# Retiming the second layer's feed-forward tail and the next input load in the shared step order

A Trainium2 kernel in raw Bass, reviewed for correctness before it was run.

## The reference

~~~python
import numpy as np
import jax
import jax.numpy as jnp
def _softmax(x, axis=-1):
    return jax.nn.softmax(x, axis=axis)
def _gelu(x):
    return jax.nn.gelu(x, approximate=True)
def _silu(x):
    return jax.nn.silu(x)
def _sigmoid(x):
    return jax.nn.sigmoid(x)
def _layernorm(x, axis=-1, eps=1e-05):
    m = jnp.mean(x, axis=axis, keepdims=True)
    v = jnp.var(x, axis=axis, keepdims=True)
    return (x - m) / jnp.sqrt(v + eps)
def _scatter_add(tgt, idx, src, axis=0):
    return tgt.at[idx].add(src)
def _segment_sum(src, seg, n):
    return jax.ops.segment_sum(src, seg, n)
kernel_name = 'mk_seq_preln_d2_jaxref_r4_dcb6ec'
def setup_inputs(seed: int=0):
    np.random.seed(seed)
    _w = jnp.asarray
    def _L0_attn_setup():
        import jax, jax.numpy as jnp
        import numpy as np
        B, T, D, H = (4, 512, 256, 16)
        HEAD_DIM = D // H
        LOCAL_WINDOW = 128
        def _rotate_half(t):
            t1, t2 = jnp.split(t, 2, axis=-1)
            return jnp.concatenate([-t2, t1], axis=-1)
        def _apply_rope(q, k):
            Tq, d = (q.shape[2], q.shape[3])
            half = d // 2
            theta = 1.0 / 10000.0 ** (jnp.arange(half, dtype=jnp.float32) / half)
            pos = jnp.arange(Tq, dtype=jnp.float32)
            freqs = pos[:, None] * theta[None, :]
            freqs = jnp.concatenate([freqs, freqs], axis=-1)
            cos = jnp.cos(freqs)[None, None]
            sin = jnp.sin(freqs)[None, None]
            q = q * cos + _rotate_half(q) * sin
            k = k * cos + _rotate_half(k) * sin
            return (q, k)
        key = jax.random.key(seed)
        k1, k2, k3 = jax.random.split(key, 3)
        x = jax.random.normal(k1, (B, T, D), dtype=jnp.float32)
        Wqkv = jax.random.normal(k2, (D, 3 * D), dtype=jnp.float32) * 0.02
        Wout = jax.random.normal(k3, (D, D), dtype=jnp.float32) * 0.02
        return {'x': x, 'Wqkv': Wqkv, 'Wout': Wout}
    _L0_attn_in = _L0_attn_setup()
    def _L0_ffn_setup():
        import jax, jax.numpy as jnp
        import numpy as np
        D, H, N, K = (256, 512, 8, 2)
        B, S = (4, 512)
        key = jax.random.key(seed)
        ks = jax.random.split(key, 4)
        x = jax.random.normal(ks[0], (B, S, D), dtype=jnp.float32)
        Wr = jax.random.normal(ks[1], (N, D), dtype=jnp.float32) / np.sqrt(D)
        br = jnp.zeros((N,), jnp.float32)
        Wl1 = jax.random.normal(ks[2], (N, D, 2 * H), dtype=jnp.float32) / np.sqrt(D)
        bl1 = jnp.zeros((N, 2 * H), jnp.float32)
        Wl2 = jax.random.normal(ks[3], (N, H, D), dtype=jnp.float32) / np.sqrt(H)
        bl2 = jnp.zeros((N, D), jnp.float32)
        biases_N = jnp.zeros((N,), jnp.float32)
        return {'x': x, 'Wr': Wr, 'br': br, 'Wl1': Wl1, 'bl1': bl1, 'Wl2': Wl2, 'bl2': bl2, 'biases_N': biases_N}
    _L0_ffn_in = _L0_ffn_setup()
    def _L1_attn_setup():
        import jax, jax.numpy as jnp
        import numpy as np
        import math
        NUM_HEADS = 16
        DIM = 256
        DH = DIM // NUM_HEADS
        THETA = 10000.0
        SCALE_BASE = 512.0
        def _rotate_half(x):
            x = x.reshape(*x.shape[:-1], -1, 2)
            x1, x2 = (x[..., 0], x[..., 1])
            return jnp.stack((-x2, x1), axis=-1).reshape(*x1.shape[:-1], -1)
        def _xpos_rotate(q, k):
            s = q.shape[2]
            t = jnp.arange(s, dtype=jnp.float32)
            inv_freq = 1.0 / THETA ** (jnp.arange(0, DH, 2, dtype=jnp.float32) / DH)
            freqs = t[:, None] * inv_freq[None, :]
            freqs = jnp.repeat(freqs, 2, axis=-1)
            cos, sin = (jnp.cos(freqs), jnp.sin(freqs))
            base = (jnp.arange(0, DH, 2, dtype=jnp.float32) + 0.4 * DH) / (1.4 * DH)
            power = (t - s // 2) / SCALE_BASE
            scale = base[None, :] ** power[:, None]
            scale = jnp.concatenate((scale, scale), axis=-1)
            q = q * cos * scale + _rotate_half(q) * sin * scale
            inv_scale = 1.0 / scale
            k = k * cos * inv_scale + _rotate_half(k) * sin * inv_scale
            return (q, k)
        key = jax.random.key(seed)
        ks = jax.random.split(key, 5)
        b, s = (2, 512)
        w_scale = DIM ** (-0.5)
        return {'x': jax.random.normal(ks[0], (b, s, DIM), jnp.float32), 'Wq': jax.random.normal(ks[1], (DIM, DIM), jnp.float32) * w_scale, 'bq': jnp.zeros((DIM,), jnp.float32), 'Wk': jax.random.normal(ks[2], (DIM, DIM), jnp.float32) * w_scale, 'bk': jnp.zeros((DIM,), jnp.float32), 'Wv': jax.random.normal(ks[3], (DIM, DIM), jnp.float32) * w_scale, 'bv': jnp.zeros((DIM,), jnp.float32), 'Wo': jax.random.normal(ks[4], (DIM, DIM), jnp.float32) * w_scale, 'bo': jnp.zeros((DIM,), jnp.float32)}
    _L1_attn_in = _L1_attn_setup()
    def _L1_ffn_setup():
        import jax, jax.numpy as jnp
        import numpy as np
        EPS = 1e-05
        @jax.custom_vjp
        def ste_quantize(w):
            scale = jnp.maximum(jnp.mean(jnp.abs(w)), EPS)
            return jnp.clip(jnp.round(w / scale), -1.0, 1.0)
        def _ste_fwd(w):
            return (ste_quantize(w), None)
        def _ste_bwd(_, g):
            return (g,)
        ste_quantize.defvjp(_ste_fwd, _ste_bwd)
        key = jax.random.key(seed)
        k1, k2 = jax.random.split(key)
        x = jax.random.normal(k1, (8, 2048, 256), dtype=jnp.float32)
        weight = jax.random.normal(k2, (256, 256), dtype=jnp.float32) * 0.02
        return {'x': x, 'weight': weight}
    _L1_ffn_in = _L1_ffn_setup()
    _d = {'L0_attn_x': _L0_attn_in['x'], 'L0_attn_Wqkv': _L0_attn_in['Wqkv'], 'L0_attn_Wout': _L0_attn_in['Wout'], 'L0_ffn_Wr': _L0_ffn_in['Wr'], 'L0_ffn_br': _L0_ffn_in['br'], 'L0_ffn_Wl1': _L0_ffn_in['Wl1'], 'L0_ffn_bl1': _L0_ffn_in['bl1'], 'L0_ffn_Wl2': _L0_ffn_in['Wl2'], 'L0_ffn_bl2': _L0_ffn_in['bl2'], 'L0_ffn_biases_N': _L0_ffn_in['biases_N'], 'L1_attn_Wq': _L1_attn_in['Wq'], 'L1_attn_bq': _L1_attn_in['bq'], 'L1_attn_Wk': _L1_attn_in['Wk'], 'L1_attn_bk': _L1_attn_in['bk'], 'L1_attn_Wv': _L1_attn_in['Wv'], 'L1_attn_bv': _L1_attn_in['bv'], 'L1_attn_Wo': _L1_attn_in['Wo'], 'L1_attn_bo': _L1_attn_in['bo'], 'L1_ffn_weight': _L1_ffn_in['weight']}
    _x0 = _d['L0_attn_x']
    _d['L0_attn_x'] = jax.random.normal(jax.random.fold_in(jax.random.key(seed), 1), (16, 512, 256), dtype=_x0.dtype)
    del _x0
    return _d
def reference(L0_attn_x, L0_attn_Wqkv, L0_attn_Wout, L0_ffn_Wr, L0_ffn_br, L0_ffn_Wl1, L0_ffn_bl1, L0_ffn_Wl2, L0_ffn_bl2, L0_ffn_biases_N, L1_attn_Wq, L1_attn_bq, L1_attn_Wk, L1_attn_bk, L1_attn_Wv, L1_attn_bv, L1_attn_Wo, L1_attn_bo, L1_ffn_weight):
    def _L0_attn_ref(x, Wqkv, Wout):
        import jax, jax.numpy as jnp
        import numpy as np
        B, T, D, H = (4, 512, 256, 16)
        HEAD_DIM = D // H
        LOCAL_WINDOW = 128
        def _rotate_half(t):
            t1, t2 = jnp.split(t, 2, axis=-1)
            return jnp.concatenate([-t2, t1], axis=-1)
        def _apply_rope(q, k):
            Tq, d = (q.shape[2], q.shape[3])
            half = d // 2
            theta = 1.0 / 10000.0 ** (jnp.arange(half, dtype=jnp.float32) / half)
            pos = jnp.arange(Tq, dtype=jnp.float32)
            freqs = pos[:, None] * theta[None, :]
            freqs = jnp.concatenate([freqs, freqs], axis=-1)
            cos = jnp.cos(freqs)[None, None]
            sin = jnp.sin(freqs)[None, None]
            q = q * cos + _rotate_half(q) * sin
            k = k * cos + _rotate_half(k) * sin
            return (q, k)
        Bx, Tx, C = x.shape
        h, d, w = (H, HEAD_DIM, LOCAL_WINDOW)
        qkv = x @ Wqkv
        q, k, v = jnp.split(qkv, 3, axis=-1)
        q = q.reshape(Bx, Tx, h, d).transpose(0, 2, 1, 3)
        k = k.reshape(Bx, Tx, h, d).transpose(0, 2, 1, 3)
        v = v.reshape(Bx, Tx, h, d).transpose(0, 2, 1, 3)
        q, k = _apply_rope(q, k)
        idx = jnp.arange(Tx)
        dist = idx[None, :] - idx[:, None]
        allowed = (dist <= 0) & (dist >= -(w - 1))
        scores = jnp.einsum('bhqd,bhkd->bhqk', q, k) / jnp.sqrt(jnp.float32(d))
        scores = jnp.where(allowed[None, None], scores, -jnp.inf)
        weights = jax.nn.softmax(scores, axis=-1)
        out = jnp.einsum('bhqk,bhkd->bhqd', weights, v)
        out = out.transpose(0, 2, 1, 3).reshape(Bx, Tx, C)
        return out @ Wout
    def _L0_ffn_ref(x, Wr, br, Wl1, bl1, Wl2, bl2, biases_N):
        import jax, jax.numpy as jnp
        import numpy as np
        D, H, N, K = (256, 512, 8, 2)
        B, S = (4, 512)
        Bb, Ss, Dd = x.shape
        scores_BSN = jnp.einsum('bsd,nd->bsn', x, Wr) + br
        w_BSN = jax.nn.softmax(scores_BSN, axis=-1)
        _, idx_BSK = jax.lax.top_k(scores_BSN + biases_N[None, None, :], K)
        val_BSK = jnp.take_along_axis(w_BSN, idx_BSK, axis=-1)
        val_BSK = val_BSK / jnp.sum(val_BSK, axis=-1, keepdims=True)
        M = Bb * Ss
        x_MD = x.reshape(M, Dd)
        idx_MK = idx_BSK.reshape(M, K)
        val_MK = val_BSK.reshape(M, K)
        h_NM2H = jnp.einsum('md,ndh->nmh', x_MD, Wl1) + bl1[:, None, :]
        a_NMH, b_NMH = (h_NM2H[..., :H], h_NM2H[..., H:])
        y_NMD = jnp.einsum('nmh,nhd->nmd', jax.nn.silu(a_NMH) * b_NMH, Wl2) + bl2[:, None, :]
        ew_MN = jnp.zeros((M, N), x.dtype)
        ew_MN = ew_MN.at[jnp.arange(M)[:, None], idx_MK].set(val_MK)
        y_MD = jnp.einsum('mn,nmd->md', ew_MN, y_NMD)
        return y_MD.reshape(Bb, Ss, Dd)
    def _L1_attn_ref(x, Wq, bq, Wk, bk, Wv, bv, Wo, bo):
        import jax, jax.numpy as jnp
        import numpy as np
        import math
        NUM_HEADS = 16
        DIM = 256
        DH = DIM // NUM_HEADS
        THETA = 10000.0
        SCALE_BASE = 512.0
        def _rotate_half(x):
            x = x.reshape(*x.shape[:-1], -1, 2)
            x1, x2 = (x[..., 0], x[..., 1])
            return jnp.stack((-x2, x1), axis=-1).reshape(*x1.shape[:-1], -1)
        def _xpos_rotate(q, k):
            s = q.shape[2]
            t = jnp.arange(s, dtype=jnp.float32)
            inv_freq = 1.0 / THETA ** (jnp.arange(0, DH, 2, dtype=jnp.float32) / DH)
            freqs = t[:, None] * inv_freq[None, :]
            freqs = jnp.repeat(freqs, 2, axis=-1)
            cos, sin = (jnp.cos(freqs), jnp.sin(freqs))
            base = (jnp.arange(0, DH, 2, dtype=jnp.float32) + 0.4 * DH) / (1.4 * DH)
            power = (t - s // 2) / SCALE_BASE
            scale = base[None, :] ** power[:, None]
            scale = jnp.concatenate((scale, scale), axis=-1)
            q = q * cos * scale + _rotate_half(q) * sin * scale
            inv_scale = 1.0 / scale
            k = k * cos * inv_scale + _rotate_half(k) * sin * inv_scale
            return (q, k)
        b, s, _ = x.shape
        def split_heads(t):
            return t.reshape(b, s, NUM_HEADS, DH).transpose(0, 2, 1, 3)
        q_mat = split_heads(x @ Wq.T + bq)
        k_mat = split_heads(x @ Wv.T + bv)
        v_mat = split_heads(x @ Wk.T + bk)
        q_mat, k_mat = _xpos_rotate(q_mat, k_mat)
        scores = jnp.einsum('bhqd,bhkd->bhqk', q_mat, k_mat) / math.sqrt(DH * NUM_HEADS)
        causal = jnp.tril(jnp.ones((s, s), dtype=bool))
        scores = jnp.where(causal[None, None], scores, -jnp.inf)
        weights = jax.nn.softmax(scores, axis=-1)
        inter = jnp.einsum('bhqk,bhkd->bhqd', weights, v_mat)
        inter = inter.transpose(0, 2, 1, 3).reshape(b, s, DIM)
        return inter @ Wo.T + bo
    def _L1_ffn_ref(x, weight):
        import jax, jax.numpy as jnp
        import numpy as np
        EPS = 1e-05
        @jax.custom_vjp
        def ste_quantize(w):
            scale = jnp.maximum(jnp.mean(jnp.abs(w)), EPS)
            return jnp.clip(jnp.round(w / scale), -1.0, 1.0)
        def _ste_fwd(w):
            return (ste_quantize(w), None)
        def _ste_bwd(_, g):
            return (g,)
        ste_quantize.defvjp(_ste_fwd, _ste_bwd)
        w_ternary = ste_quantize(weight)
        scale = jnp.maximum(jnp.mean(jnp.abs(weight)), EPS)
        return jnp.einsum('bsi,oi->bso', x, w_ternary * scale)
    x = L0_attn_x
    x = x + _L0_attn_ref(_layernorm(x, axis=-1), L0_attn_Wqkv, L0_attn_Wout)
    x = x + _L0_ffn_ref(_layernorm(x, axis=-1), L0_ffn_Wr, L0_ffn_br, L0_ffn_Wl1, L0_ffn_bl1, L0_ffn_Wl2, L0_ffn_bl2, L0_ffn_biases_N)
    x = x + _L1_attn_ref(_layernorm(x, axis=-1), L1_attn_Wq, L1_attn_bq, L1_attn_Wk, L1_attn_bk, L1_attn_Wv, L1_attn_bv, L1_attn_Wo, L1_attn_bo)
    x = x + _L1_ffn_ref(_layernorm(x, axis=-1), L1_ffn_weight)
    return x
_drawn_inputs = setup_inputs
def setup_inputs(seed=0):
    import zlib
    import numpy as np
    out = dict(_drawn_inputs(seed))
    spreads = {'L0_ffn_br': (0.0, 0.1),
     'L0_ffn_bl1': (0.0, 0.1),
     'L0_ffn_bl2': (0.0, 0.1),
     'L0_ffn_biases_N': (0.0, 0.1),
     'L1_attn_bq': (0.0, 2.0),
     'L1_attn_bk': (0.0, 0.1),
     'L1_attn_bv': (0.0, 2.0),
     'L1_attn_bo': (0.0, 0.1)}
    factors = {}
    for name, (base, spread) in spreads.items():
        noise = np.random.default_rng([zlib.crc32(name.encode()), seed]).standard_normal(out[name].shape)
        drawn = base * np.exp(spread * noise) if base else spread * noise
        out[name] = jnp.asarray(drawn.astype(out[name].dtype))
    for name, factor in factors.items():
        out[name] = (out[name] * factor).astype(out[name].dtype)
    return out
~~~

## The kernel before

This version passed the check below.

Parts that the change does not touch are left out, as marked.

~~~python
import numpy as np
import concourse.bass as bass
from concourse import mybir
from contextlib import ExitStack
F32 = mybir.dt.float32
F32R = mybir.dt.float32r
BF16 = mybir.dt.bfloat16
I32 = mybir.dt.int32
ALU = mybir.AluOpType
ACT = mybir.ActivationFunctionType
AX = mybir.AxisListType
B, T, D = 16, 512, 256
P = 128
NT = T // P
KC = D // P
H, DH = 16, 16
HG = 4
NG = H // HG
NE, FF = 8, 512
EPS = 1e-5
WINDOW = 128
MASKED = -1e30
STORED = (((0, 3), (0, 2), (0, 1)), ((0, 1), (0, 1), (0, 1), (1, 1), (1, 1), (2, 1)))
STORED_AT = ((0, 3, 5), (0, 1, 2, 3, 4, 5))
NR = 6
VW = DH + 1
RING = 4
ROWS = NR * DH
AUG = ROWS + 2
class Seq:
    def __init__(self, pair, c):
        self.pair, self.c = pair, c
    def __add__(self, n):
        return Seq(self.pair, self.c + n)
    @property
    def slot(self):
        return self.c % 2
    def index(self):
        return self.c if self.pair is None else self.pair * 2 + self.c
    def count(self, per_seq, n=0):
        rest = self.c * per_seq + n
        return max(rest, 0) if self.pair is None else self.pair * (2 * per_seq) + rest
    def slot_count(self, per_use):
        rest = (self.c // 2 + 1) * per_use
        return max(rest, 0) if self.pair is None else self.pair * per_use + rest
def fresh(engine):
    engine.get_value_cache().nocache = True
def bank_steps(first, width):
    out = []
    for b in range(NT):
        w = width(b)
        per = 512 // w
        out += [(b, h, per, first(b), w) for h in range(0, HG, per)]
    return out
def merged(lists):
    out = []
    for items in lists:
        out += items
    return [step for _, _, step in sorted((pos, n, step) for n, (pos, step) in enumerate(out))]
def counted(order, kinds):
    return {st: n for n, st in enumerate(st for st in order if st[0] in kinds)}
held = {}
def attention(nc, name, *args):
    held["attention"] = (name,) + args
def pipeline(nc, name, x_in, x_out, w_all, w_out, tables, biases, window, scale, consts, routed, mixed, ternary_w):
    ident_d, identb_d, masks_d = consts
    if window:
        s_steps = bank_steps(lambda b: max(0, b - 1) * P, lambda b: min(2, b + 1) * P)
        t_steps = bank_steps(lambda b: b * P, lambda b: min(2, NT - b) * P)
    else:
        s_steps = bank_steps(lambda b: 0, lambda b: (b + 1) * P)
        t_steps = bank_steps(lambda b: b * P, lambda b: (NT - b) * P)
    NSG = len(s_steps)
    NS = NSG * NG
    p_width = [w for b, h, per, q0, w in t_steps if h == 0]
    NTAB = tables.shape[0]
    parts_d = nc.dram_tensor(f"{name}_parts_dram", [2, 2, NR, 2, P, T], BF16, kind="Internal").ap()
    def main_steps(i):
        units = [(g, b) for g in range(NG) for b in range(NT)]
        t_of = {b: [k for k, st in enumerate(t_steps) if st[0] == b] for b in range(NT)}
        def scores(u):
            return [(t_steps[k][2] * t_steps[k][4] + 256, ("T", i, u[0], k)) for k in t_of[u[1]]]
        timed = scores(units[0])
        for n, u in enumerate(units):
            nxt = scores(units[n + 1]) if n + 1 < len(units) else []
            timed += nxt[:1] + [(4 * p_width[u[1]], ("PV", i) + u)] + nxt[1:]
        total, at, out = sum(c for c, _ in timed), 0, []
        for c, st in timed:
            out.append(((at + c / 2) / total, st))
            at += c
        return out
    def turn(i):
        s, m, o = i + 1, i + 2, i - 1
        out = []
        if 0 <= i < B:
            out += [(0.05, ("minus", i, 1, 0)), (0.19, ("minus", i, 1, 1))]
            main = main_steps(i)
            out += main
            done = {st[2]: pos for pos, st in main if st[0] == "PV" and st[3] == NT - 1}
            for g in range(NG):
                out.append((done[g] + 0.001, ("sums", i, g)))
                if g < NG - 1:
                    out += [(done[g] + 0.035, ("flip", i, g)), (done[g] + 0.055, ("scale", i, g))]
        if 0 <= o < B:
            out += [(0.02, ("flip", o, NG - 1)), (0.04, ("scale", o, NG - 1)), (0.08, ("back", o, 0)),
                    (0.105, ("back", o, 1)), (0.13, ("out", o, 0)), (0.15, ("out", o, 1)), (0.155, ("add", o, 0)),
                    (0.175, ("add", o, 1))]
            out += [(0.185 + 0.015 * t, ("stats2", o, t)) for t in range(NT)] + [(0.235, ("aggr2", o))]
            if routed:
                out += [(0.28 + 0.02 * t, ("norm2", o, t)) for t in range(NT)]
                out += [(0.18, ("y", o)), (0.54, ("turn2", o, 0)), (0.56, ("turn2", o, 1)), (0.64, ("score", o)),
                        (0.736, ("exp2", o)), (0.842, ("place", o))]
                out += [(0.70 + 0.0142 * k, ("gates", o, k)) for k in range(20)]
            else:
                out += [(0.255 + 0.015 * t, ("norm2", o, t)) for t in range(NT)]
                out += [(0.33, ("turn2", o, 0)), (0.345, ("turn2", o, 1)), (0.39, ("last", o, 0)), (0.405, ("last", o, 1)),
                        (0.42, ("final", o, 0)), (0.435, ("final", o, 1)), (0.44, ("y", o))]
        if routed and 0 <= i - 2 < B:
            out += [(0.20 + 0.055 * k, ("scatter", i - 2, k)) for k in range(2 * NT)]
        if routed:
            for j, at in ((2 * i, 0.14), (2 * i + 1, 0.40)):
                if 0 <= j < NE * NW // WCOLS:
                    out += [(at, ("fetch", j)), (at + 0.16, ("high", j)), (at + 0.17, ("rest", j)), (at + 0.20, ("keep", j))]
            if i == B:
                out.append((0.03, ("pads",)))
        if 0 <= s < B:
            lo, hi = 0.03, 0.97
            out += [(lo + (hi - lo) * (k + 0.5) / NS, ("S", s, k // NSG, k % NSG)) for k in range(NS)]
            out += [(0.01, ("v", s)), (0.035, ("vcopy", s, 0)), (0.055, ("vcopy", s, 1)), (0.575 if mixed else 0.505, ("minus", s, 0, 0)), (0.68, ("minus", s, 0, 1))]
        for n, back in ((m, 1), (m + 1, 0)):
            if not 0 <= n < B or n == m and m and not mixed:
                continue
            if mixed:
                steps = [(0.455, ("load", n)), (1.07, ("aggr", n))]
                for t in range(NT):
                    steps += [(0.60 + 0.02 * t, ("gather", n, 0, t)), (0.76 + 0.03 * t, ("mix", n, 0, t)),
                              (0.78 + 0.03 * t, ("gather", n, 1, t)), (0.91 + 0.025 * t, ("mix", n, 1, t)),
                              (1.0 + 0.015 * t, ("stats", n, t))]
            else:
                steps = [(0.55, ("load", n)), (0.88, ("aggr", n))] + [(0.80 + 0.02 * t, ("stats", n, t)) for t in range(NT)]
            out += [(at - back, st) for at, st in steps if n == 0 and back or n and int(at) == back]
        if biases and 0 <= m < B:
            out.append((0.70, ("shift", m)))
        if biases and m == 0:
            out.append((0.22, ("bias",)))
        if mixed and s == 0:
            out.append((0.0, ("quantise",)))
        if 0 <= m < B:
            out += [(0.12 + 0.015 * t if mixed else 0.125 + 0.015 * t, ("norm", m, t)) for t in range(NT)]
            out += [(0.205, ("turn", m, 0)), (0.22, ("turn", m, 1))]
            for a in range(2):
                p = 0.265 + 0.18 * a if mixed else 0.27 + 0.13 * a
                out += [(p, ("project", m, a)), (p + 0.04, ("rope", m, a, 0)), (p + 0.065, ("rope", m, a, 1)),
                        (p + 0.15, ("part", m, a, 0)), (p + 0.21, ("part", m, a, 1)), (p + 0.27, ("store", m, a))]
            out += [(0.72 + 0.04 * g, ("stack", m, g)) for g in range(NG - 1)] + [(1.0, ("stack", m, NG - 1))]
        return out
    order = []
    for i in range(-2, B + 2):
        order += merged([turn(i)])
    bank_use = counted([st for st in order if not (st[0] in ("turn", "out", "turn2", "last") and st[2])],
                       ("v", "turn", "project", "out", "turn2", "score", "last"))
    flip_use = counted([st for st in order if st[0] != "minus" or st[3]], ("flip", "back", "minus"))
    exps_before = {st: sum(other[0] == "T" for other in order[:n]) for n, st in enumerate(order) if st[0] == "scatter"}
    ctx = ExitStack()
    with ctx:
        def sb(n, shape, dt=F32):
            return ctx.enter_context(nc.sbuf_tensor(f"{name}_{n}", shape, dt))
        semaphores = []
        def give_back():
            nc.clear_and_free_semaphores(semaphores)
            nc.all_engine_barrier()
        ctx.callback(give_back)
        def sem(n):
            semaphores.append(nc.alloc_semaphore(name=f"{name}_{n}"))
            return semaphores[-1]
        bank = [ctx.enter_context(nc.psum_tensor(f"{name}_bank{i}", [P, 512], F32)) for i in range(8)]
        WB, SB_, TB_, PVB, TRB = bank[0:2], bank[2:4], bank[4:6], bank[6], bank[7]
        wh = sb("wh", [P, KC, 3 * D], F32R)
        wl = sb("wl", [P, KC, 3 * D], F32R)
        wo = sb("wo", [P, KC, D])
        tab = sb("tab", [P, NTAB, T])
        ident = sb("ident", [P, P])
        identb = sb("identb", [P, P], BF16)
        mask = sb("mask", [P, 2, 512], BF16)
        smask = sb("smask", [P, 512], BF16)
        junk = sb("junk", [P, 2, 512], BF16)
        if biases:
            bqk = sb("bqk", [P, 4])
            boa = sb("boa", [P, D])
        power = sb("power", [P, NT])
        xt = [sb(f"xt{i}", [P, NT, D]) for i in range(RING)]
        xn = sb("xn", [P, NT, D])
        stats, stats2 = (sb(f"stats{i}", [P, NT, 6]) for i in range(2))
        mv, mv2 = (sb(f"mv{i}", [P, NT, 2]) for i in range(2))
        ve, ve2 = (sb(f"ve{i}", [P, NT]) for i in range(2))
        rstd, rstd2 = (sb(f"rstd{i}", [P, NT]) for i in range(2))
        lean, lean2 = (sb(f"lean{i}", [P, NT]) for i in range(2))
        shift, shift2 = (sb(f"shift{i}", [P, NT]) for i in range(2))
        xh = sb("xh", [P, KC, T], F32R)
        xl = sb("xl", [P, KC, T], F32R)
        rt = sb("rt", [P, 4, T])
        qk = sb("qk", [P, 2, 2, T])
        parts = sb("parts", [P, 2, 3, 2, T], BF16)
        qst = [sb(f"qst{i}", [AUG, H, T], BF16) for i in range(2)]
        kst = [sb(f"kst{i}", [AUG, H, T], BF16) for i in range(2)]
        va = [sb(f"va{i}", [P, NT, H * VW + 32 - VW]) for i in range(2)]
        nmax = sb("nmax", [P, NT, H])
        nparts = [sb(f"nparts{i}", [P, NT, 2, H // 2], BF16) for i in range(2)]
        nmt = [sb(f"nmt{i}", [H, T], BF16) for i in range(2)]
        pr = [sb(f"pr{b}", [P, HG, p_width[b]]) for b in range(NT)]
        ou = sb("ou", [P, T])
        rec = [sb(f"rec{i}", [P, NT, HG]) for i in range(2)]
        on = sb("on", [P, NT, D])
        ot = sb("ot", [P, KC, T])
        bvc = ot[:, 0, 0:KC * P].rearrange("p (c n) -> p c n", c=KC)
        bob = ot[:, 1, 0:D]
        all_ones = ot[:, 1, D:D + P]
        if routed:
            xs, wr_d, br_d, bn_d, below_d, before_d, choice, ws_d, w1_d, w2_d, starts_d, kept = routed
            gate, place, expert, taken = choice
            rn, row, tile_tab, per_expert, yrow, scattered, padded = kept
            ws = sb("ws", [P, 2, WCOLS])
            starts = sb("starts", [P, NE + NE * NE + TILES + NJ])
            base = sb("base", [P, 2, B * NT])
            below = sb("below", [P, NE, NE])
            before = sb("before", [P, P], BF16)
            ones = sb("ones", [P, P], BF16)
            numbers = sb("numbers", [P, NE])
            wr = sb("wr", [P, KC, NE])
            brb = sb("brb", [P, NE])
            bnb = sb("bnb", [P, NE])
            sc = sb("sc", [P, NT, NE])
            bs = sb("bs", [P, NT, NE])
            ex = sb("ex", [P, NT, NE])
            gt = sb("gt", [P, NT, NE, NE])
            ge = sb("ge", [P, NT, NE, NE])
            rank = sb("rank", [P, NT, NE])
            red = sb("red", [P, 4, NT])
            hot = sb("hot", [P, 2, NT, NE])
            picked = sb("picked", [P, 3, 2, NT, NE])
            weight = sb("weight", [P, 2, NT])
            spot = sb("spot", [P, 2, NT])
            who = sb("who", [P, 2, NT])
            chosen = sb("chosen", [P, NT, NE], BF16)
            pos = sb("pos", [P, NT, NE])
        if mixed:
            ys, gate_d, yrow_d = mixed
            gate = sb("gate", [P, 2, B * NT])
            yrow = sb("yrow", [P, 2, B * NT], I32)
            yg = sb("yg", [P, NT, D])
            tern = sb("tern", [P, KC, D])
            factor = sb("factor", [P, 1])
        const_loaded, ident_loaded, index_loaded, w_loaded, ones_loaded = (
            sem(n) for n in ("const_loaded", "ident_loaded", "index_loaded", "w_loaded", "ones_loaded"))
        wh_done, wl_done, fills, ones_done, set_done, bias_step, tern_step = (
            sem(n) for n in ("wh_done", "wl_done", "fills", "ones_done", "set_done", "bias_step", "tern_step"))
        w_raw = rt[:, :, :].rearrange("p n t -> p (n t)")[:, 0:KC * 3 * D].rearrange("p (c n) -> p c n", c=KC)
        loads = [(tab[:, :, :], tables.rearrange("n p t -> p n t")),
                 (identb[:, :], identb_d), (mask[:, :, :], masks_d[:, 2:4, :]),
                 (smask[:, T - 2 * P if window else T - P:T], masks_d[:, 0 if window else 1, 0:2 * P if window else P])]
        by_group = w_out.rearrange("(j p) g n -> j p g n", j=HG)
        for g in range(NG):
            loads.append((wo[g % 2 * HG * DH:(g % 2 + 1) * HG * DH, g // 2, :], by_group[:, 0:DH, g, :]))
        if routed:
            loads += [(below[:, :, :], below_d.partition_broadcast(P)), (before[:, :], before_d),
                      (wr[:, :, :], wr_d), (brb[:, :], br_d.partition_broadcast(P)),
                      (bnb[:, :], bn_d.partition_broadcast(P)), (starts[:, :], starts_d.partition_broadcast(P))]
        if mixed:
            tw, tq = on[:, 0:KC, :], on[:, KC:2 * KC, :]
            inverse, rowsum = (mv2[:, :, :].rearrange("p t n -> p (t n)")[:, n:n + 1] for n in range(2))
            loads.append((tw, ternary_w.rearrange("(c p) n -> p c n", p=P)))
        if biases:
            bq2, bv2, bo2 = biases
            loads += [(bqk[:, :], bq2), (bob, bo2.partition_broadcast(P))]
            loads += [(bvc[:, c, 0:1], bv2[c * P:(c + 1) * P].unsqueeze(1)) for c in range(KC)]
        x_loaded = [sem(f"x_loaded{i}") for i in range(RING)]
        parts_stored = [sem(f"parts_stored{i}") for i in range(2)]
        stack_loaded = [[sem(f"stack_loaded{i}{g}") for g in range(NG)] for i in range(2)]
        nmax_loaded = [[sem(f"nmax_loaded{i}{half}") for half in range(2)] for i in range(2)]
        y_stored = [sem(f"y_stored{i}") for i in range(RING)]
        stats_done, stats2_done = sem("stats_done"), sem("stats2_done")
        var_done, var2_done = sem("var_done"), sem("var2_done")
        ve_done, ve2_done = sem("ve_done"), sem("ve2_done")
        rstd_done, rstd2_done = sem("rstd_done"), sem("rstd2_done")
        shift_done, shift2_done = sem("shift_done"), sem("shift2_done")
        xn_done, xn2_done = sem("xn_done"), sem("xn2_done")
        shifted = sem("shifted")
        exped = sem("exped")
        chosen_done = sem("chosen_done")
        gates_step = sem("gates_step")
        rows_done = sem("rows_done")
        counted_rows = sem("counted_rows")
        ws_loaded, high_done, rest_done, ws_stored = (sem(n) for n in ("ws_loaded", "high_done", "rest_done", "ws_stored"))
        plan_step = sem("plan_step")
        gathered = [sem(f"gathered{t}") for t in range(NT)]
        mixed_in = sem("mixed_in")
        bank_full = [sem(f"bank_full{n}") for n in range(2)]
        bank_free = [sem(f"bank_free{n}") for n in range(2)]
        xh_done = sem("xh_done")
        xl_done = sem("xl_done")
        qk_rotated = sem("qk_rotated")
        part0_done = sem("part0_done")
        rest1_done = sem("rest1_done")
        part1_done = sem("part1_done")
        part2_done = sem("part2_done")
        s_done = sem("s_done")
        max_done = sem("max_done")
        nhigh_done = sem("nhigh_done")
        nparts_done = sem("nparts_done")
        t_done = sem("t_done")
        exp_done = sem("exp_done")
        pv_done = sem("pv_done")
        pv_copied = sem("pv_copied")
        flip_full = sem("flip_full")
        flip_free = sem("flip_free")
        rec_done = sem("rec_done")
        res_done = sem("res_done")
        block = ctx.enter_context(nc.Block())
        @block.sync
        def _(sp):
            if mixed:
                sp.dma_start(yrow[:, :, :], yrow_d).then_inc(index_loaded, 16)
                sp.dma_start(gate[:, :, :], gate_d).then_inc(index_loaded, 16)
            sp.dma_start(xt[0][:, :, :], x_in[0].rearrange("(t p) d -> p t d", p=P)).then_inc(x_loaded[0], 16)
            sp.dma_start(w_raw, w_all).then_inc(w_loaded, 16)
            sp.dma_start(ident[:, :], ident_d).then_inc(ident_loaded, 16)
            for dst, src in loads:
                sp.dma_start(dst, src).then_inc(const_loaded, 16)
            sp.wait_ge(ones_done, 1)
            for i in range(2):
                sp.dma_start(kst[i][ROWS:AUG, :, :], junk[0:2 * H, 0, :]).then_inc(ones_loaded, 16)
            for st in order:
                if st[0] == "fetch":
                    j = st[1]
# ... lines 335 to 343 left out
                elif st[0] == "pads":
                    sp.wait_ge(counted_rows, 1)
                    zeros = ws[:, 0, 0:D].unsqueeze(1).broadcast_to([P, 2 * NT, D])
                    for e in range(NE):
                        n = sp.value_load(per_expert[0:1, e:e + 1], min_val=0, max_val=(B - 1) * T)
                        sp.dma_start(xs[bass.ds(n + e * REGION, 2 * TILE), :].rearrange("(t p) d -> p t d", p=P), zeros)\
                            .then_inc(padded, 16)
                elif st[0] == "load" and st[1]:
                    m = st[1]
                    if m >= RING:
# ... lines 354 to 391 left out
        def _(pool):
# ... lines 393 to 400 left out
            for st in order:
                if st[0] == "rest":
                    j = st[1]
                    pool.wait_ge(high_done, j + 1)
                    nc.gpsimd.tensor_tensor(ws[:, 1, :].bitcast(F32R), ws[:, 1, :], ws[:, 0, :], ALU.subtract)\
                        .then_inc(rest_done, 1)
                elif st[0] == "aggr":
                    m = st[1]
                    pool.wait_ge(var_done, m + 1)
# ... lines 410 to 474 left out
        def _(act):
            act.wait_ge(w_loaded, 16)
            nc.scalar.copy(wh[:, :, :], w_raw).then_inc(wh_done, 1)
            for st in order:
# ... lines 479 to 482 left out
                elif st[0] == "norm":
                    m, t = st[1:]
                    if t == 0:
# ... lines 486 to 488 left out
                        if mixed and m >= 4:
                            act.wait_ge(bank_full[1], bank_use["turn2", m - 4, 0] + 1)
                    nc.scalar.activation(xn[:, t, :], xt[m % RING][:, t, :], ACT.Identity,
                                         bias=shift[:, t:t + 1], scale=rstd[:, t:t + 1]).then_inc(xn_done, 1)
                elif st[0] == "norm2":
                    o, t = st[1:]
                    if t == 0:
                        act.wait_ge(shift2_done, o + 1)
                        if o:
                            act.wait_ge(bank_full[1], bank_use["turn2", o - 1, 0] + 1)
                        if routed:
                            act.wait_ge(scattered[o % 2], 16 * 2 * NT * (o // 2))
# ... lines 501 to 503 left out
                    nc.scalar.activation(dst[:, t, :], xt[o % RING][:, t, :], ACT.Identity,
                                         bias=shift2[:, t:t + 1], scale=rstd2[:, t:t + 1]).then_inc(xn2_done, 1)
                elif st[0] == "turn2":
                    o, c = st[1:]
                    act.wait_ge(bank_full[c], bank_use["turn2", o, 0] + 1)
                    act.wait_ge(bank_full[1], bank_use["out", o, 0] + 1)
                    nc.scalar.copy(ot[:, c, :], WB[c][:, :]).then_inc(bank_free[c], 1)
# ... lines 511 to 571 left out
        def _(dve):
            GATES = 18
# ... lines 574 to 589 left out
            for st in order:
# ... lines 591 to 616 left out
                elif st[0] == "stats":
# ... lines 618 to 622 left out
                    nc.vector.bn_stats(stats[:, t, :], xt[m % RING][:, t, :]).then_inc(stats_done, 1)
                elif st[0] == "aggr":
                    m = st[1]
                    dve.wait_ge(stats_done, NT * (m + 1))
# ... lines 627 to 647 left out
                elif st[0] == "aggr2":
# ... lines 649 to 653 left out
                    last.then_inc(var2_done, 1)
                elif st[0] == "final":
                    o, n = st[1:]
                    dve.wait_ge(bank_full[n], bank_use["last", o, 0] + 1)
# ... lines 658 to 892 left out
        def _(pe):
# ... lines 894 to 903 left out
            for st in order:
# ... lines 905 to 913 left out
                elif st[0] == "turn":
# ... lines 915 to 920 left out
                    last.then_inc(bank_full[c], 1)
                elif st[0] == "turn2":
                    o, c = st[1:]
                    pe.wait_ge(xn2_done, NT * (o + 1))
                    pe.wait_ge(bank_free[c], bank_use["turn2", o, 0])
                    src = rn[o % 2] if routed else xn
                    for t in range(NT):
# ... lines 928 to 949 left out
                elif st[0] == "last":
# ... lines 951 to 954 left out
                    if n == 0:
                        pe.wait_ge(bank_free[1], bank_use["turn2", o, 0] + 1)
                    for t in range(2 * n, 2 * n + 2):
                        for c in range(KC):
# ... lines 959 to 1067 left out
TILE = T
REGION = B * T + TILE
TILES = (2 * B * T + NE * (TILE - 1)) // TILE
FC = FF // P
NJ = B * T // TILE
NW = KC * 2 * FF + FC * D
WCOLS = 2 * FF
# ... lines 1075 to 1086 left out
def experts(nc, xs, ys, w1_d, b1_d, w2_d, b2_d, starts_d, ident_d, choice, yrow):
    gate, place, expert, taken = choice
    gate_d = nc.dram_tensor("gate_dram", [P, 2, B * NT], F32, kind="Internal").ap()
    yrow_d = nc.dram_tensor("yrow_dram", [P, 2, B * NT], I32, kind="Internal").ap()
    ws_d = nc.dram_tensor("ws_dram", [NE, P, 2, NW], F32, kind="Internal").ap()
    held["choice"] = (gate_d, yrow_d)
    ctx = ExitStack()
    with ctx:
        def sb(n, shape, dt=F32):
            return ctx.enter_context(nc.sbuf_tensor(f"e_{n}", shape, dt))
        def sem(n):
            return ctx.enter_context(nc.semaphore(f"e_{n}"))
# ... lines 1099 to 1106 left out
        bank = [ctx.enter_context(nc.psum_tensor(f"e_bank{i}", [P, 512], F32)) for i in range(8)]
        AB, BB, YB, TB = bank[0:2], bank[2:4], bank[4:6], bank[6:8]
# ... lines 1109 to 1142 left out
        with nc.Block() as block:
            @block.sync
            def _(sp):
# ... lines 1146 to 1167 left out
                def step(s, m):
                    fresh(sp)
                    if m and s:
                        after = m + 1
                        final = isinstance(after.index(), int) and after.index() == TILES
                        e = expert_of(m)
                        r = None if final else row_of(after)
                        weights_of(m, e, None if final else lambda: rows_of(after, r))
                    elif m:
                        e, r0, r1 = expert_of(m), row_of(m), row_of(m + 1)
# ... lines 1178 to 1328 left out
def masks():
# ... lines 1330 to 1332 left out
    return np.stack([np.tile(m, (1, 512 // m.shape[1])) for m in (
# ... lines 1334 to 1337 left out
def kernel(**inputs):
# ... lines 1339 to 1372 left out
    d = {k: nc.dram_tensor(f"in_{k}", v.shape, mybir.dt.from_np(v.dtype), kind="ExternalInput").ap()
         for k, v in arrays.items()}
    out = nc.dram_tensor("out", [B, T, D], F32, kind="ExternalOutput").ap()
    x1, x2, x3 = (nc.dram_tensor(n, [B, T, D], F32, kind="Internal").ap() for n in ("x1", "x2", "x3"))
    consts = (d["ident"], d["identb"], d["masks"])
    attention(nc, "a0", d["x"], x1, d["w0"], d["wo0"], d["tab0"], None, True, DH ** -0.5, consts)
    xs = nc.dram_tensor("xs", [NE * REGION, D], F32, kind="Internal").ap()
    ys = nc.dram_tensor("ys", [TILES * TILE, D], F32, kind="Internal").ap()
    with ExitStack() as ctx:
        gate, place, expert = (ctx.enter_context(nc.sbuf_tensor(n, [P, 2, B * NT], F32))
                               for n in ("gate", "place", "expert"))
        taken = ctx.enter_context(nc.sbuf_tensor("taken", [P, NE], F32))
        yrow = ctx.enter_context(nc.sbuf_tensor("yrow", [P, 2, B * NT], I32))
# ... lines 1386 to 1395 left out
~~~

## The change

The second-layer pipeline places every unit of work at a fractional position within a turn, and all engines walk the same sorted order. This version moves the ternary feed-forward tail (`turn2`, `last`, `final`, `y`) later by 0.025 of a turn. The second transpose then comes after both rotary steps of the first projection, and the norm gets more time to finish. The ring `load` moves by the same amount, so it still follows the store that frees its slot.

~~~diff
--- before.py
+++ after.py
@@ -112,10 +112,10 @@
                         (0.736, ("exp2", o)), (0.842, ("place", o))]
                 out += [(0.70 + 0.0142 * k, ("gates", o, k)) for k in range(20)]
             else:
                 out += [(0.255 + 0.015 * t, ("norm2", o, t)) for t in range(NT)]
-                out += [(0.33, ("turn2", o, 0)), (0.345, ("turn2", o, 1)), (0.39, ("last", o, 0)), (0.405, ("last", o, 1)),
-                        (0.42, ("final", o, 0)), (0.435, ("final", o, 1)), (0.44, ("y", o))]
+                out += [(0.355, ("turn2", o, 0)), (0.37, ("turn2", o, 1)), (0.415, ("last", o, 0)), (0.43, ("last", o, 1)),
+                        (0.445, ("final", o, 0)), (0.46, ("final", o, 1)), (0.465, ("y", o))]
         if routed and 0 <= i - 2 < B:
             out += [(0.20 + 0.055 * k, ("scatter", i - 2, k)) for k in range(2 * NT)]
         if routed:
             for j, at in ((2 * i, 0.14), (2 * i + 1, 0.40)):
@@ -130,9 +130,9 @@
         for n, back in ((m, 1), (m + 1, 0)):
             if not 0 <= n < B or n == m and m and not mixed:
                 continue
             if mixed:
-                steps = [(0.455, ("load", n)), (1.07, ("aggr", n))]
+                steps = [(0.48, ("load", n)), (1.07, ("aggr", n))]
                 for t in range(NT):
                     steps += [(0.60 + 0.02 * t, ("gather", n, 0, t)), (0.76 + 0.03 * t, ("mix", n, 0, t)),
                               (0.78 + 0.03 * t, ("gather", n, 1, t)), (0.91 + 0.025 * t, ("mix", n, 1, t)),
                               (1.0 + 0.015 * t, ("stats", n, t))]
~~~

## The check

The check is the build for the chip, then a run in the instruction-level simulator with its race detector on. The run must end, and the outputs must be finite and agree with the reference within bounds. The ways it can end:

A. it passes
B. a data race: two accesses to the same memory (SBUF, PSUM or DRAM) that nothing orders, a PSUM bank conflict among them
C. a semaphore race: a wait that different increments can meet, or an increment or clear that is not ordered with a wait and can change what the wait sees
D. deadlock or hang: instructions wait on each other for ever, whether the build finds the cycle, the simulator stops, or the run times out
E. NaN or inf turns up in an output or on the way
F. wrong values: finite, but they differ from the reference by more than the check allows
G. a read of memory that was never written or still holds another tile's data, or an access out of bounds
H. the build refuses the kernel: no space, an operand or instruction that the hardware rules do not allow, or a check of the builder such as low-precision accumulation
I. the chip stops the program with an error

## The review, before the run

The edit changes no instruction. It changes only the order in which PE, DVE and ACT walk their steps in the non-routed pipeline. The risk is a step that waits, in program order, for something another engine issues only after work that is itself blocked.

**WB banks, PE against DVE (least trusted).** `WB = bank[0:2]` serves `v`, `out`, `turn`, `project`, `turn2` and `last` in turn. `bank_use` gives each pair of claims one number, and a claim waits for that many releases, as in `pe.wait_ge(bank_free[c], bank_use["turn2", o, 0])`. `project` is one step counted as one use of both banks, and two `rope` steps drain it.

Old order:
- `last` 0.39, 0.405
- `final` 0.42, 0.435
- `project(m,1)` at 0.265 + 0.18 = 0.445

Both releases by `final` came before the next claim.

New order:
- `last` 0.415, 0.43
- `final(o,0)` 0.445
- `project(m,1)` still 0.445
- `final(o,1)` 0.46

The release of bank 1 now sits after the claim that needs it. That is harmless only if DVE can reach `final(o,1)` without anything PE issues after `project`.

**What lies between on DVE.** With `window` false, `s_steps` has 1+2+4+4 = 11 entries, so `NS` = 44. `S` step k sits at 0.03 + 0.94·(k+0.5)/44. For k = 19 that is 0.4466, inside (0.445, 0.46). k = 18 is at 0.425 and k = 20 at 0.468. The row maximum of an `S` bank has to be taken by DVE, because GpSimd cannot read PSUM (Trainium skill, PSUM page) and the maxima are a free-axis reduction.

**First trip with all parties: i = 1 (o = 0, s = 2, m = 3).** Uses before it are 3 in turn -2, 4 in turn -1 and 4 in turn 0. Turn 1 then numbers `v` 11, `out` 12, `turn` 13, `project` 14, `turn2` 15, `last` 16, `project(3,1)` 17.
- PE at `project(3,1)` needs `bank_free[1]` ≥ 17. Only 16 have arrived; the 17th is `final(0,1)`.
- DVE finishes `final(0,0)`, then meets `("S", 2, 1, 8)` and waits on `s_done` for a matmul that PE issues after `project(3,1)`.
- `final(0,1)` is behind that wait in DVE's in-order stream.

PE waits for DVE and DVE waits for PE. No other engine makes the 17th release of bank 1. The tie at 0.445 does not matter, since `final(o,1)` is late whichever way it sorts.

**What could save it.** The `S` branch of DVE and the `project` branch of PE are not shown. A DVE handler lagging one `S` step would avoid the cycle. Nothing suggests one: `SB_` already has two banks, and `for st in order` is shared. The other releases in this pipeline precede the next claim: `vcopy` 0.055 before `out` 0.13, `add` 0.175 before `turn` 0.205, `rope` 0.33 before `turn2` bank 1.

**Checked and safe.**
- `turn2` 0.355/0.37 now follows `rope(m,0,1)` 0.33, so that claim is cleaner than before.
- `last` 0.415 follows ACT's `turn2` copies, which increment `bank_free[c]`.
- `last(o,1)` 0.43 stays before `project` 0.445, so the use numbers agree for both banks.
- `xn`: the next turn's `norm` waits for `bank_full[1]` at `bank_use["turn2", m - 4, 0] + 1`, which tracks the moved step.
- `ot` is next written by `back` in the following turn, after `last`.
- `y` 0.465 precedes `load` 0.48, keeping the ring-slot order for `xt[o % RING]`; `gather` starts at 0.60.
- Shapes, dtypes, constants and numerics are untouched. The routed pipeline does not take either edited line.

Chances: A 10%, B 2%, C 1%, D 84%, E 0.5%, F 1%, G 0.5%, H 0.5%, I 0.5%.

Forecast: D.

## The result

The version deadlocked.

~~~text
DeadlockException: Deadlock detected!
simulate(): machine quiescent with 47 timeline(s) still parked — deadlock:
  core 0 I-17621: parked on SemWait { wait: SyncWait { sync_type: semaphore, id: 189, ant_name: Some("a1_bank_free1"), wait_mode: sem_ge_imm, wait_value: Some(17), wait_reg: None }, receive_overhead_ns: 0 }
  core 0 I-18328: parked on SemWait { wait: SyncWait { sync_type: semaphore, id: 195, ant_name: Some("a1_part1_done"), wait_mode: sem_ge_imm, wait_value: Some(7), wait_reg: None }, receive_overhead_ns: 35 }
  core 0 I-18330: parked on DeviceAcquire { device: Engine { engine: Pool, component: WAIT_STAGE }, role: OTHER, parts: DeviceParts { mask: 65535, mode: 0 } }
  core 0 I-19445: parked on SemWait { wait: SyncWait { sync_type: semaphore, id: 201, ant_name: Some("a1_t_done"), wait_mode: sem_ge_imm, wait_value: Some(65), wait_reg: None }, receive_overhead_ns: 8 }
  core 0 I-19447: parked on DeviceAcquire { device: Engine { engine: Activation, component: WAIT_STAGE }, role: OTHER, parts: DeviceParts { mask: 65535, mode: 0 } }
  core 0 I-22377: parked on SemWait { wait: SyncWait { sync_type: semaphore, id: 197, ant_name: Some("a1_s_done"), wait_mode: sem_ge_imm, wait_value: Some(108), wait_reg: None }, receive_overhead_ns: 7 }
  core 0 I-22379: parked on DeviceAcquire { device: Engine { engine: DVE, component: WAIT_STAGE }, role: OTHER, parts: DeviceParts { mask: 65535, mode: 0 } }
  core 0 I-22381: parked on DeviceAcquire { device: Engine { engine: DVE, component: WAIT_STAGE }, role: OTHER, parts: DeviceParts { mask: 65535, mode: 0 } }
  core 0 I-22383: parked on DeviceAcquire { device: Engine { engine: DVE, component: WAIT_STAGE }, role: OTHER, parts: DeviceParts { mask: 65535, mode: 0 } }
  core 0 I-26028: parked on DeviceAcquire { device: Engine { engine: PE, component: WAIT_STAGE }, role: OTHER, parts: DeviceParts { mask: 65535, mode: 0 } }
  core 0 I-26028: parked on SemWait { wait: SyncWait { sync_type: semaphore, id: 189, ant_name: Some("a1_bank_free1"), wait_mode: sem_ge_imm, wait_value: Some(17), wait_reg: None }, receive_overhead_ns: 29 }
  core 0 I-26029: parked on DeviceAcquire { device: Engine { engine: PE, component: WAIT_STAGE }, role: OTHER, parts: DeviceParts { mask: 65535, mode: 0 } }
  core 0 I-26030: parked on DeviceAcquire { device: Engine { engine: PE, component: WAIT_STAGE }, role: OTHER, parts: DeviceParts { mask: 65535, mode: 0 } }
  core 0 I-26031: parked on DeviceAcquire { device: Engine { engine: PE, component: WAIT_STAGE }, role: OTHER, parts: DeviceParts { mask: 65535, mode: 0 } }
[cut]
~~~

## The repair

A later version passed the same check. Against the failing version:

~~~diff
--- before.py
+++ after.py
@@ -107,20 +107,20 @@
                     (0.175, ("add", o, 1))]
             out += [(0.185 + 0.015 * t, ("stats2", o, t)) for t in range(NT)] + [(0.235, ("aggr2", o))]
             if routed:
                 out += [(0.28 + 0.02 * t, ("norm2", o, t)) for t in range(NT)]
                 out += [(0.18, ("y", o)), (0.54, ("turn2", o, 0)), (0.56, ("turn2", o, 1)), (0.64, ("score", o)),
                         (0.736, ("exp2", o)), (0.842, ("place", o))]
                 out += [(0.70 + 0.0142 * k, ("gates", o, k)) for k in range(20)]
             else:
                 out += [(0.255 + 0.015 * t, ("norm2", o, t)) for t in range(NT)]
-                out += [(0.355, ("turn2", o, 0)), (0.37, ("turn2", o, 1)), (0.415, ("last", o, 0)), (0.43, ("last", o, 1)),
-                        (0.445, ("final", o, 0)), (0.46, ("final", o, 1)), (0.465, ("y", o))]
+                out += [(0.355, ("turn2", o, 0)), (0.37, ("turn2", o, 1)), (0.41, ("last", o, 0)), (0.42, ("last", o, 1)),
+                        (0.435, ("final", o, 0)), (0.445, ("final", o, 1)), (0.45, ("y", o))]
         if routed and 0 <= i - 2 < B:
             out += [(0.20 + 0.055 * k, ("scatter", i - 2, k)) for k in range(2 * NT)]
         if routed:
             for j, at in ((2 * i, 0.14), (2 * i + 1, 0.40)):
                 if 0 <= j < NE * NW // WCOLS:
                     out += [(at, ("fetch", j)), (at + 0.16, ("high", j)), (at + 0.17, ("rest", j)), (at + 0.20, ("keep", j))]
             if i == B:
                 out.append((0.03, ("pads",)))
         if 0 <= s < B:
@@ -143,22 +143,22 @@
             out.append((0.70, ("shift", m)))
         if biases and m == 0:
             out.append((0.22, ("bias",)))
         if mixed and s == 0:
             out.append((0.0, ("quantise",)))
         if 0 <= m < B:
             out += [(0.12 + 0.015 * t if mixed else 0.125 + 0.015 * t, ("norm", m, t)) for t in range(NT)]
             out += [(0.205, ("turn", m, 0)), (0.22, ("turn", m, 1))]
             for a in range(2):
-                p = 0.265 + 0.18 * a if mixed else 0.27 + 0.13 * a
+                p = 0.265 + 0.19 * a if mixed else 0.27 + 0.13 * a
                 out += [(p, ("project", m, a)), (p + 0.04, ("rope", m, a, 0)), (p + 0.065, ("rope", m, a, 1)),
                         (p + 0.15, ("part", m, a, 0)), (p + 0.21, ("part", m, a, 1)), (p + 0.27, ("store", m, a))]
-            out += [(0.72 + 0.04 * g, ("stack", m, g)) for g in range(NG - 1)] + [(1.0, ("stack", m, NG - 1))]
+            out += [(0.735 + 0.04 * g, ("stack", m, g)) for g in range(NG - 1)] + [(1.0, ("stack", m, NG - 1))]
         return out
     order = []
     for i in range(-2, B + 2):
         order += merged([turn(i)])
     bank_use = counted([st for st in order if not (st[0] in ("turn", "out", "turn2", "last") and st[2])],
                        ("v", "turn", "project", "out", "turn2", "score", "last"))
     flip_use = counted([st for st in order if st[0] != "minus" or st[3]], ("flip", "back", "minus"))
     exps_before = {st: sum(other[0] == "T" for other in order[:n]) for n, st in enumerate(order) if st[0] == "scatter"}
     ctx = ExitStack()
~~~

## Which parts matter

Each of these was run through the same check:

- only the part of the repair at lines 116 to 117 (from `out += [(0.355, ("turn2", o, 0)), (0.37, ("turn2", o, 1)), (0.415, ("l`) of the failing version: passed the check
- only the part of the repair at lines 152 to 155 (from `p = 0.265 + 0.18 * a if mixed else 0.27 + 0.13 * a`) of the failing version: passed the check

## Why

**The lines.** The failing version has `(0.445, ("final", o, 0)), (0.46, ("final", o, 1)), (0.465, ("y", o))`, while `p = 0.265 + 0.18 * a if mixed else 0.27 + 0.13 * a` still puts `project(m,1)` at 0.445. `final(o,1)` gives back bank 1, and it now comes after the claim that needs it. Before the change it stood at 0.435.

**What stands between.** With `window` false, `bank_steps` gives 1+2+4+4 = 11 score steps per group, so `NS` = 44. Score step k sits at 0.03 + 0.94·(k+0.5)/44: k=18 at 0.4252, k=19 at 0.4466, k=20 at 0.4680.

**Code order in turn 1 (o=0, s=2, m=3), the first turn with an `o`, an `s` and an `m`:**
- PE: `last(0,1)` 0.43, `project(3,1)` 0.445, score step 19 at 0.4466.
- DVE: `final(0,0)` 0.445, score step 19 at 0.4466, `final(0,1)` 0.46.

**The counts.**
- Bank uses before turn 1 are 3, 4 and 4. Turn 1 numbers `v` 11, `out` 12, `turn` 13, `project` 14, `turn2` 15, `last` 16, `project(3,1)` 17. PE is parked on `a1_bank_free1` at 17, and the 17th release is `final(0,1)`.
- DVE is parked on `a1_s_done` at 108 = 2·44 + 20, which is score step 19 of sequence 2 at one increment per step.

PE waits for a release that lies behind DVE's score step. DVE waits for a score matmul that lies behind PE's `project`.

**The other parked waits follow.** ACT's `a1_t_done` 65 = 44 + 21 fits the 21st `T` step of sequence 1, which PE has not issued. I-17621 names no engine. Its value equals `bank_use["last", 0, 0] + 1`, which fits the `y` store on SP, an inference because those lines are left out. The producer of `a1_part1_done` is not shown, so Pool's wait at 7 is not traced here.

**The repair.** Two parts each passed alone.
- The first part moves `last` to 0.41/0.42 and `final` to 0.435/0.445. Both releases now precede score step 19 on DVE. The one wait of `final` that is printed is for `last`, which PE issues before `project`.
- The second part's `0.19` puts `project(m,1)` at 0.455. PE then issues score step 19 before it blocks. DVE passes that step and reaches `final(0,1)` at 0.46, before step 20 at 0.468. Claim and release stay inverted, but no score step lies between them.

Both cure the cycle by reordering, and no check is silenced. With both, the release (0.445) is again ahead of the claim (0.455).

The move of `stack` from 0.72 to 0.735 does not touch the cycle. With 0.19, `store(m,1)` falls at 0.725, so that move looks like a companion that keeps `stack` behind `store`. The 0.19 without it was not run, and neither was the `stack` move alone. `y` at 0.45 follows `final`. The `load` at 0.48 stays and has nothing to do with the fault.

**Not settled.** The bodies of `project` and of the DVE score step, and the rest of `final` after its printed wait, are left out, so their waits and the release of bank 1 by `final` are inferred from the tool's values, which match the counts exactly. The first part clears step 19 by only 0.0016 of a turn.

## On a chip

Yes, it would hang on a chip as well: PE and DVE each run their own instruction stream and each would wait on a semaphore that only the other's later work can raise. This rests on the code and on the Trainium skill's "Debugging Trainium Hangs", which lists unsatisfiable semaphore waits among the usual causes of a kernel-level hang. No chip run is shown.

## The review in hindsight

The review was right, in letter and in cause. The deciding step was setting "The release of bank 1 now sits after the claim that needs it" against the score steps and finding that "For k = 19 that is 0.4466, inside (0.445, 0.46)".

Its count for turn 1 gave `project(3,1)` the value 17, which is the value in the tool's wait. The step it named, `("S", 2, 1, 8)`, is k = 19 and gives 2·44 + 20 = 108, the other parked value.

It rightly did not treat the inverted order as a fault in itself: "harmless only if DVE can reach `final(o,1)` without anything PE issues after `project`". The second part of the repair, run alone, confirms this, since claim and release stay inverted there and the check passes.

It left open that a DVE handler might lag one score step, since those lines are left out. The wait at 108 closes that doubt. No real flaw shows in the argument.

## What to carry to other kernels

When steps of a shared static order are retimed, list for each buffer the position of its release and of its next claim. If the release now comes after the claim, look for any step between them that makes the releasing engine wait, directly or through another engine, on work that the claiming engine issues after the claim; one such step closes a cycle. Compute the positions of evenly spread steps as numbers, because here a single score step in a gap of 0.015 decided the result. Repeat this for the first trip in which all the stages overlap.
